# Partition-major token numbering for the DRAM row table and the expert partial sums, with new pacing of the final read-back

A Trainium2 kernel in raw Bass, reviewed for correctness before it was run.

## The reference

~~~python
import numpy as np
import jax
import jax.numpy as jnp
def _softmax(x, axis=-1):
    return jax.nn.softmax(x, axis=axis)
def _gelu(x):
    return jax.nn.gelu(x, approximate=True)
def _silu(x):
    return jax.nn.silu(x)
def _sigmoid(x):
    return jax.nn.sigmoid(x)
def _layernorm(x, axis=-1, eps=1e-05):
    m = jnp.mean(x, axis=axis, keepdims=True)
    v = jnp.var(x, axis=axis, keepdims=True)
    return (x - m) / jnp.sqrt(v + eps)
def _scatter_add(tgt, idx, src, axis=0):
    return tgt.at[idx].add(src)
def _segment_sum(src, seg, n):
    return jax.ops.segment_sum(src, seg, n)
kernel_name = 'mk_metaformer_d1_conv_nhwc512_r4_4f874f'
def setup_inputs(seed: int=0):
    np.random.seed(seed)
    _w = jnp.asarray
    def _rec_inputs():
        import jax
        import jax.numpy as jnp
        _gk = jax.random.key(seed)
        x = -0.0003929 + 0.9999 * jax.random.normal(jax.random.fold_in(_gk, 1), (8, 16, 16, 128), jnp.float32)
        return x
    x = _rec_inputs()
    def _L0_conv_setup():
        import jax, jax.numpy as jnp
        import numpy as np
        HEADS = 8
        DIM_HEAD = 16
        LN_EPS = 1e-05
        def _layernorm(x, gamma, beta):
            mu = jnp.mean(x, axis=-1, keepdims=True)
            var = jnp.mean(jnp.square(x - mu), axis=-1, keepdims=True)
            return (x - mu) * jax.lax.rsqrt(var + LN_EPS) * gamma + beta
        key = jax.random.key(seed)
        k1, k2 = jax.random.split(key)
        B, L, W, C = (8, 16, 16, 128)
        inner = HEADS * DIM_HEAD
        x = jax.random.normal(k1, (B, L, W, C), dtype=jnp.float32)
        w_qkv = jax.random.normal(k2, (C, 3 * inner), dtype=jnp.float32) * 0.02
        q_gamma = jnp.ones((DIM_HEAD,), dtype=jnp.float32)
        q_beta = jnp.zeros((DIM_HEAD,), dtype=jnp.float32)
        k_gamma = jnp.ones((DIM_HEAD,), dtype=jnp.float32)
        k_beta = jnp.zeros((DIM_HEAD,), dtype=jnp.float32)
        return {'x': x, 'w_qkv': w_qkv, 'q_gamma': q_gamma, 'q_beta': q_beta, 'k_gamma': k_gamma, 'k_beta': k_beta}
    _L0_conv_all = _L0_conv_setup()
    _L0_conv_in = {k: v for k, v in _L0_conv_all.items() if k in ('w_qkv', 'q_gamma', 'q_beta', 'k_gamma', 'k_beta')}
    del _L0_conv_all
    def _L0_ffn_setup():
        import jax, jax.numpy as jnp
        import numpy as np
        DIM = 128
        NE = 8
        TOPK = 2
        CF = 1.2
        HID = 4 * DIM
        B, S = (8, 1024)
        key = jax.random.key(seed)
        ks = jax.random.split(key, 4)
        s = 0.02
        return {'x': jax.random.normal(ks[0], (B, S, DIM), jnp.float32), 'gate_w': jax.random.normal(ks[1], (NE, DIM), jnp.float32) * s, 'gate_b': jnp.zeros((NE,), jnp.float32), 'w1': jax.random.normal(ks[2], (NE, DIM, HID), jnp.float32) * s, 'b1': jnp.zeros((NE, HID), jnp.float32), 'w2': jax.random.normal(ks[3], (NE, HID, DIM), jnp.float32) * s, 'b2': jnp.zeros((NE, DIM), jnp.float32)}
    _L0_ffn_all = _L0_ffn_setup()
    _L0_ffn_in = {k: v for k, v in _L0_ffn_all.items() if k in ('gate_w', 'gate_b', 'w1', 'b1', 'w2', 'b2')}
    del _L0_ffn_all
    return {'x': x, 'L0_conv_w_qkv': _L0_conv_in['w_qkv'], 'L0_conv_q_gamma': _L0_conv_in['q_gamma'], 'L0_conv_q_beta': _L0_conv_in['q_beta'], 'L0_conv_k_gamma': _L0_conv_in['k_gamma'], 'L0_conv_k_beta': _L0_conv_in['k_beta'], 'L0_ffn_gate_w': _L0_ffn_in['gate_w'], 'L0_ffn_gate_b': _L0_ffn_in['gate_b'], 'L0_ffn_w1': _L0_ffn_in['w1'], 'L0_ffn_b1': _L0_ffn_in['b1'], 'L0_ffn_w2': _L0_ffn_in['w2'], 'L0_ffn_b2': _L0_ffn_in['b2']}
def reference(x, L0_conv_w_qkv, L0_conv_q_gamma, L0_conv_q_beta, L0_conv_k_gamma, L0_conv_k_beta, L0_ffn_gate_w, L0_ffn_gate_b, L0_ffn_w1, L0_ffn_b1, L0_ffn_w2, L0_ffn_b2):
    import jax
    import jax.numpy as jnp
    def _L0_conv_ref(x, w_qkv, q_gamma, q_beta, k_gamma, k_beta):
        import jax, jax.numpy as jnp
        import numpy as np
        HEADS = 8
        DIM_HEAD = 16
        LN_EPS = 1e-05
        def _layernorm(x, gamma, beta):
            mu = jnp.mean(x, axis=-1, keepdims=True)
            var = jnp.mean(jnp.square(x - mu), axis=-1, keepdims=True)
            return (x - mu) * jax.lax.rsqrt(var + LN_EPS) * gamma + beta
        B, L, W, C = x.shape
        n = L * W
        xf = x.reshape(B, n, C)
        qkv = xf @ w_qkv
        q, k, v = jnp.split(qkv, 3, axis=-1)
        def to_heads(t):
            return t.reshape(B, n, HEADS, DIM_HEAD).transpose(0, 2, 1, 3)
        q, k, v = (to_heads(q), to_heads(k), to_heads(v))
        q = _layernorm(q, q_gamma, q_beta)
        k = _layernorm(k, k_gamma, k_beta)
        dots = jnp.einsum('bhnd,bhne->bhde', k, v)
        out = jnp.einsum('bhnd,bhde->bhne', q, dots) * (1.0 / n)
        out = out.transpose(0, 2, 1, 3).reshape(B, L, W, HEADS * DIM_HEAD)
        return out
    def _L0_ffn_ref(x, gate_w, gate_b, w1, b1, w2, b2):
        import jax, jax.numpy as jnp
        import numpy as np
        DIM = 128
        NE = 8
        TOPK = 2
        CF = 1.2
        HID = 4 * DIM
        B, S = (8, 1024)
        Bq, Sq, D = x.shape
        T = Bq * Sq
        cap = int(CF * T / NE)
        xf = x.reshape(T, D)
        probs = jax.nn.softmax(xf @ gate_w.T + gate_b, axis=-1)
        topw, topi = jax.lax.top_k(probs, TOPK)
        onehot = jax.nn.one_hot(topi, NE, dtype=topw.dtype)
        w_te = jnp.einsum('tk,tke->te', topw, onehot)
        routed = onehot.sum(axis=1) > 0
        wm = jnp.where(routed, w_te, -1.0)
        sel_w, sel_idx = jax.lax.top_k(wm.T, cap)
        sel_w = jnp.maximum(sel_w, 0.0)
        xg = xf[sel_idx]
        h = jax.nn.gelu(jnp.einsum('ecd,edh->ech', xg, w1) + b1[:, None, :], approximate=False)
        out = jnp.einsum('ech,ehd->ecd', h, w2) + b2[:, None, :]
        weighted = out * sel_w[..., None]
        of = jnp.zeros((T, D), x.dtype).at[sel_idx.reshape(-1)].add(weighted.reshape(-1, D))
        return of.reshape(Bq, Sq, D)
    def _gn(v, G=32, eps=1e-05):
        B_, H_, W_, C_ = v.shape
        g = v.reshape(B_, H_, W_, G, C_ // G)
        m = jnp.mean(g, axis=(1, 2, 4), keepdims=True)
        s = jnp.var(g, axis=(1, 2, 4), keepdims=True)
        return ((g - m) / jnp.sqrt(s + eps)).reshape(v.shape)
    def _ln_c(v, eps=1e-06):
        m = jnp.mean(v, axis=-1, keepdims=True)
        s = jnp.var(v, axis=-1, keepdims=True)
        return (v - m) / jnp.sqrt(s + eps)
    def _ln_t(v, eps=1e-05):
        m = jnp.mean(v, axis=-1, keepdims=True)
        s = jnp.var(v, axis=-1, keepdims=True)
        return (v - m) / jnp.sqrt(s + eps)
    def _to_tokens(v):
        B_, H_, W_, C_ = v.shape
        return v.reshape(B_, H_ * W_, C_)
    def _from_tokens(t, like):
        return t.reshape(like.shape)
    x = x + _L0_conv_ref(_ln_c(x), L0_conv_w_qkv, L0_conv_q_gamma, L0_conv_q_beta, L0_conv_k_gamma, L0_conv_k_beta)
    t = _to_tokens(x)
    t = t + _L0_ffn_ref(_ln_t(t), L0_ffn_gate_w, L0_ffn_gate_b, L0_ffn_w1, L0_ffn_b1, L0_ffn_w2, L0_ffn_b2)
    x = _from_tokens(t, x)
    return x
_drawn_inputs = setup_inputs
def setup_inputs(seed=0):
    import zlib
    import numpy as np
    out = dict(_drawn_inputs(seed))
    spreads = {'L0_conv_q_gamma': (1.0, 0.534),
     'L0_conv_q_beta': (0.0, 0.704),
     'L0_conv_k_gamma': (1.0, 0.2),
     'L0_conv_k_beta': (0.0, 0.8),
     'L0_ffn_gate_b': (0.0, 0.8),
     'L0_ffn_b1': (0.0, 0.8),
     'L0_ffn_b2': (0.0, 0.434)}
    factors = {'L0_ffn_gate_w': 2.836, 'L0_ffn_w1': 5.593, 'L0_ffn_w2': 5.106}
    for name, (base, spread) in spreads.items():
        noise = np.random.default_rng([zlib.crc32(name.encode()), seed]).standard_normal(out[name].shape)
        drawn = base * np.exp(spread * noise) if base else spread * noise
        out[name] = jnp.asarray(drawn.astype(out[name].dtype))
    for name, factor in factors.items():
        out[name] = (out[name] * factor).astype(out[name].dtype)
    return out
~~~

## The kernel before

This version passed the check below.

Parts that the change does not touch are left out, as marked.

~~~python
from contextlib import ExitStack
import numpy as np
import concourse.bass as bass
from concourse import mybir
F32 = mybir.dt.float32
F16 = mybir.dt.float16
BF16 = mybir.dt.bfloat16
U16 = mybir.dt.uint16
U32 = mybir.dt.uint32
ALU = mybir.AluOpType
ACT = mybir.ActivationFunctionType
AX = mybir.AxisListType.X
P = 128
HEADS, DH = 8, 16
TOPK = 2
CAP_FACTOR = 1.2
LN_C_EPS, LN_H_EPS, LN_T_EPS = 1e-6, 1e-5, 1e-5
HALF_BITS, DIGIT_BITS = 15, 3
def build(nc, x, w_qkv, q_gamma, q_beta, k_gamma, k_beta, gate_w, gate_b, w1, b1, w2, b2, out):
    B, L, W, C = x.shape
    N = L * W
    T = B * N
    E, _, HID = w1.shape
    NT = T // P
    TPB = N // P
    HC = HID // P
    CAP = int(CAP_FACTOR * T / E)
    CHUNKS = [(c * P, min(P, CAP - c * P)) for c in range(-(-CAP // P))]
    NC = len(CHUNKS)
    LAST, HALF = NC - 1, P // 2
    assert CHUNKS[LAST][1] <= HALF and E % 2 == 0
    TE = NT * E
    ROW = C + 2 * E
    SPILL = (2 + E) * T
    MAJ = 32
    SUB = P // MAJ
    CM = NC * SUB
    GROUPS = ((0, 2), (2, 4), (4, 8))
    PER_PAIR = 2 * NC + 1
    PER_HALF = HALF_BITS // DIGIT_BITS
    ROUNDS = [(half, HALF_BITS - DIGIT_BITS * (i + 1)) for half in range(2) for i in range(PER_HALF)]
    NR = len(ROUNDS)
    CAND = 2 ** DIGIT_BITS - 1
    FAR = 4096.0
    CUTS = (0, 3 * NT // 8, 3 * NT // 4, NT)
    GATHERS_AFTER = (10, 3, 4, 3)
    QUARTERS = [(q * NT // 4, (q + 1) * NT // 4) for q in range(4)]
    X_PARTS = [(0, 1), (1, 2), (2, B // 2), (B // 2, B)]
    def part_of(b):
        return next(n for n, (_, end) in enumerate(X_PARTS) if b < end)
    assert C == P and TE == P and HEADS * DH == C
    x_d = x.rearrange("b l w c -> (b l w) c").rearrange("(t p) c -> p t c", p=P)
    out_rows = out.rearrange("b l w c -> (b l w) c")
    out_d = out_rows.rearrange("(t p) c -> p t c", p=P)
    table = nc.dram_tensor("table", [T, ROW], F32, kind="Internal").ap()
    table_d = table.rearrange("(t p) c -> p t c", p=P)
    parts = nc.dram_tensor("parts", [SPILL + (E // 2 + 1) * P, C], F32, kind="Internal").ap()
    parts_d = parts[0:2 * T, :].rearrange("(k t p) c -> p k t c", k=2, p=P)
    parts_flat = parts[0:2 * T, :].rearrange("(p t) c -> p (t c)", p=P)
    with ExitStack() as ctx:
        def sb(name, shape, dt=F32):
            return ctx.enter_context(nc.sbuf_tensor(name, shape, dt))
        def sem(name):
            return ctx.enter_context(nc.semaphore(name))
        x_sb = sb("x_sb", [P, NT, C])
        wqkv = sb("wqkv", [C, 3 * C])
        vecs = sb("vecs", [P, 4, DH])
        gate_rows = sb("gate_rows", [E, C])
        gate_bias = sb("gate_bias", [P, E])
        b1_rows = sb("b1_rows", [E * HC, P])
        b2_sb = sb("b2_sb", [P, E, C])
        w1_sb = sb("w1_sb", [C, E, HID])
        w2_sb = sb("w2_sb", [P, E, HC, C])
        ident = sb("ident", [P, P])
        ones = sb("ones", [P, P])
        head_mask = sb("head_mask", [P, P])
        sqrt_first = sb("sqrt_first", [P, 1])
        head_mean = sb("head_mean", [P, P])
        upto = sb("upto", [P, P], BF16)
        warm_rhs = sb("warm_rhs", [P, 512], BF16)
        ones16 = sb("ones16", [P, P], BF16)
        minus16 = sb("minus16", [P, P], BF16)
        minus_far = sb("minus_far", [P, P], BF16)
        spill_id = sb("spill_id", [P, NT, E])
        third_up = sb("third_up", [P, E])
        zeros = sb("zeros", [P, 8 * C])
        token16 = sb("token16", [P, NT], F16)
        iota_maj = sb("iota_maj", [P, MAJ, NT], U16)
        iota_cm = sb("iota_cm", [P, CM, NT], U16)
        fold64 = sb("fold64", [P, P // 2])
        fold32 = sb("fold32", [P, MAJ])
        own_block = sb("own_block", [P, P // MAJ])
        steps_of = sb("steps_of", [P, NR, CAND, E])
        first_cand = sb("first_cand", [P, 3, CAND, E], U16)
        tile_run = sb("tile_run", [P, 2, E, NT])
        expert_run = sb("expert_run", [P, TE])
        spread = sb("spread", [P, SUB, P], F16)
        eps = sb("eps", [P, 2])
        zero1 = sb("zero1", [P, 1])
        col_mean = sb("col_mean", [P, P])
        w_h = sb("w_h", [C, 3 * C])
        w_c = sb("w_c", [C, 3 * C])
        w_sum = sb("w_sum", [C, 2 * HEADS])
        q_rows = sb("q_rows", [1, 2, HEADS, DH])
        q_cols = sb("q_cols", [P, 2])
        kbeta_rows = sb("kbeta_rows", [P, HEADS, DH])
        stat = sb("stat", [P, NT, 6])
        mv = sb("mv", [P, NT, 2])
        eps_var = sb("eps_var", [P, NT])
        std = sb("std", [P, NT])
        rstd = sb("rstd", [P, NT])
        xT = sb("xT", [C, T])
        q_work = sb("q_work", [P, 2, T])
        qT, qsqT = q_work[:, 0, :], q_work[:, 1, :]
        kv = sb("kv", [P, NT, 2 * C])
        ksq = sb("ksq", [P, NT, C])
        kss = sb("kss", [P, NT, HEADS])
        kq_var = sb("kq_var", [P, NT, 2, HEADS])
        kq_std = sb("kq_std", [P, NT, 2, HEADS])
        kq_rstd = sb("kq_rstd", [P, NT, 2, HEADS])
        kn = ksq
        dots = sb("dots", [P, B, P])
        att = sb("att", [P, NT, C])
        xb = sb("xb", [P, NT, C])
        x1 = att
        stat2 = sb("stat2", [P, NT, 6])
        mv2 = sb("mv2", [P, NT, 2])
        std2 = sb("std2", [P, NT])
        rstd2 = sb("rstd2", [P, NT])
        rows = sb("rows", [P, NT, ROW])
        x1T = xT
        shift2 = sb("shift2", [P, NT])
        gate_c = sb("gate_c", [E, C])
        gate_sum = sb("gate_sum", [E, 1])
        gateT = sb("gateT", [C, E])
        b1T = sb("b1T", [P, E * HC])
        logit = sb("logit", [P, NT, E])
        shifted = sb("shifted", [P, NT, E])
        expd = sb("expd", [P, NT, E])
        prob = sb("prob", [P, NT, E])
        g1 = sb("g1", [P, NT, E])
        g2 = sb("g2", [P, NT, E])
        g3 = sb("g3", [P, NT, E])
        g4 = sb("g4", [P, NT, E])
        s1 = sb("s1", [P, NT])
        s2 = sb("s2", [P, NT])
        s3 = sb("s3", [P, NT])
        s4 = sb("s4", [P, NT])
# ... lines 149 to 177 left out
        PAIR_ROWS = 2 * LAST + 1
# ... lines 179 to 183 left out
        wb2 = sb("wb2", [P, 2, NC, C])
        y = q_work[:, :, :].rearrange("p a t -> p (a t)")[:, 0:E * LAST * C].rearrange(
            "p (e n c) -> p e n c", e=E, n=LAST)
        xg_rows = xg.bitcast(U32)
        TAILS = E // 2 + 1
# ... lines 189 to 191 left out
        banks = [ctx.enter_context(nc.psum_tensor(f"bank{i}", [P, 512], F32)) for i in range(8)]
# ... lines 193 to 201 left out
        ps_tails = [banks[0], banks[0], banks[4]]
        ps_cnt = banks[7]
        x_in = [sem(f"x_in{n}") for n in range(len(X_PARTS))]
        wqkv_in, vecs_in, gate_in, b_in, w1_in, w2_in = (sem(n) for n in (
            "wqkv_in", "vecs_in", "gate_in", "b_in", "w1_in", "w2_in"))
        pool_step, dve_step = sem("pool_step"), sem("dve_step")
        ident_ready, const_ready, warm_ready = sem("ident_ready"), sem("const_ready"), sem("warm_ready")
        wh_ready, wv_ready, wmean_done, wc_ready, vec_ready, gatec_ready = (
            sem("wh_ready"), sem("wv_ready"), sem("wmean_done"), sem("wc_ready"), sem("vec_ready"), sem("gatec_ready"))
        rows_ready = sem("rows_ready")
        cols_T, cols_ready, eps_ready = sem("cols_T"), sem("cols_ready"), sem("eps_ready")
        gate_T, b1T_done = sem("gate_T"), sem("b1T_done")
        var_ready, std_ready, rstd_ready = sem("var_ready"), sem("std_ready"), sem("rstd_ready")
        T_done, T_copied = sem("T_done"), sem("T_copied")
        q_done, q_copied, kv_done, kv_copied = sem("q_done"), sem("q_copied"), sem("kv_done"), sem("kv_copied")
        qss_done, kqvar_ready, kqstd_ready, kqrstd_ready, kn_ready = (
            sem("qss_done"), sem("kqvar_ready"), sem("kqstd_ready"), sem("kqrstd_ready"), sem("kn_ready"))
        d_done, dots_ready, o_done, o_used, x1_ready = (
            sem("d_done"), sem("dots_ready"), sem("o_done"), sem("o_used"), sem("x1_ready"))
        var2_ready, std2_ready, shift2_ready, x2_ready = (
            sem("var2_ready"), sem("std2_ready"), sem("shift2_ready"), sem("x2_ready"))
        T1_done, T1_copied, logit_done = sem("T1_done"), sem("T1_copied"), sem("logit_done")
        shifted_ready, exp_ready, routed_ready = sem("shifted_ready"), sem("exp_ready"), sem("routed_ready")
        compared, summed, member_ready, run_done = (
            sem("compared"), sem("summed"), sem("member_ready"), sem("run_done"))
        onehot_ready, grid_done, grid_ready, index_done, index_ready = (
            sem("onehot_ready"), sem("grid_done"), sem("grid_ready"), sem("index_done"), sem("index_ready"))
        pair_gathered = [sem(f"pair_gathered{g}") for g in range(E // 2)]
        gathered = [sem(f"gathered{e}") for e in range(E)]
        xgT_done, xgT_ready, h_done, h_ready, y_done, y_ready = (
            sem("xgT_done"), sem("xgT_ready"), sem("h_done"), sem("h_ready"), sem("y_done"), sem("y_ready"))
        table_out, cleared, weights_ready = sem("table_out"), sem("cleared"), sem("weights_ready")
        search_const, count_const, slot_const = sem("search_const"), sem("count_const"), sem("slot_const")
        pool_started = sem("pool_started")
        zeros_ready, put_early, put_last = sem("zeros_ready"), sem("put_early"), sem("put_last")
        first_in = [sem(f"first_in{q}") for q in range(4)]
        second_in = [sem(f"second_in{q}") for q in range(4)]
        summed_out, out_done = sem("summed_out"), sem("out_done")
        block = ctx.enter_context(nc.Block())
        def img(b):
            return slice(b * TPB, (b + 1) * TPB)
        def cols(b):
            return slice(b * N, (b + 1) * N)
        def xg_chunk(e, c):
            if c < LAST:
                return xg[:, e // 2, e % 2 * LAST + c, :]
            at = e % 2 * HALF
            return xg[at:at + CHUNKS[LAST][1], e // 2, 2 * LAST, :]
        EARLY_PUTS = LAST * (E - 1) + E // 2
        def tail_of(e):
            return (E // 2, 0) if e == E - 1 else (e // 2, e % 2 * HALF)
        def group_of(e):
            return next((e0, e1) for e0, e1 in GROUPS if e0 <= e < e1)
        def index_at(e, c):
            e0, _ = group_of(e)
            return e0 // 2 * PER_PAIR + (e - e0) * NC + c
        def tail_index_at(e):
            e0, e1 = group_of(e)
            return e0 // 2 * PER_PAIR + (e1 - e0) * NC + (e - e0) // 2
        STEPS = B + 5
        def live(b):
            return 0 <= b < B
        @block.sync
        def _(sp):
            for n, (b0, b1_) in enumerate(X_PARTS):
                part = slice(b0 * TPB, b1_ * TPB)
                sp.dma_start(x_sb[:, part, :], x_d[:, part, :]).then_inc(x_in[n], 16)
                if n == 0:
                    sp.dma_start(wqkv[:, :], w_qkv).then_inc(wqkv_in, 16)
                if n == 1:
                    for k, v in enumerate((q_gamma, q_beta, k_gamma, k_beta)):
                        sp.dma_start(vecs[:, k, :], v.partition_broadcast(P)).then_inc(vecs_in, 16)
                    sp.dma_start(gate_rows[:, :], gate_w).then_inc(gate_in, 16)
            sp.dma_start(gate_bias[:, :], gate_b.partition_broadcast(P)).then_inc(gate_in, 16)
            sp.dma_start(b1_rows[:, :], b1.rearrange("e (c p) -> (e c) p", p=P)).then_inc(b_in, 16)
            sp.dma_start(w1_sb[:, :, :], w1.rearrange("e c h -> c e h")).then_inc(w1_in, 16)
            sp.dma_start(w2_sb[:, :, :, :].rearrange("p e c d -> p (e c) d"),
                         w2.rearrange("e (c p) d -> p (e c) d", p=P)).then_inc(w2_in, 16)
            sp.dma_start(b2_sb[:, :, :].rearrange("p e c -> p (e c)"),
                         b2.rearrange("e c -> (e c)").partition_broadcast(P)).then_inc(b_in, 16)
            sp.wait_ge(zeros_ready, 1)
            for n in range(4):
                sp.dma_start(parts_flat[:, n * 8 * C:(n + 1) * 8 * C], zeros[:, :]).then_inc(cleared, 16)
            sp.wait_ge(x2_ready, NT)
            sp.wait_ge(routed_ready, 2)
            sp.dma_start(table_d, rows[:, :, :]).then_inc(table_out, 16)
            sp.wait_ge(table_out, 16)
            sp.wait_ge(cleared, 64)
            sp.wait_ge(put_early, 16 * EARLY_PUTS)
            for q, (t0, t1) in enumerate(QUARTERS):
                sp.dma_start(first_part[:, t0:t1, :], parts_d[:, 0, t0:t1, :]).then_inc(first_in[q], 16)
            sp.wait_ge(put_last, 16 * NC)
            for q, (t0, t1) in enumerate(QUARTERS):
                sp.dma_start(second_part[:, t0:t1, :], parts_d[:, 1, t0:t1, :]).then_inc(second_in[q], 16)
            for q, (t0, t1) in enumerate(QUARTERS):
                sp.wait_ge(summed_out, q + 1)
                sp.dma_start(out_d[:, t0:t1, :], x1[:, t0:t1, :]).then_inc(out_done, 16)
            sp.wait_ge(out_done, 64)
        @block.gpsimd
        def _(pool):
            steps = [0]
            def link(ins):
                steps[0] += 1
                ins.then_inc(pool_step, 1)
                pool.wait_ge(pool_step, steps[0])
            pool.memset(eps[:, 0:1], LN_C_EPS)
            pool.memset(eps[:, 1:2], LN_H_EPS).then_inc(eps_ready, 1)
            pool.memset(warm_rhs[:, :], 0.0).then_inc(warm_ready, 1)
            link(pool.memset(ident[:, :], 0.0))
            pool.affine_select(out=ident[:, :], in_=ident[:, :], compare_op=ALU.not_equal, fill=1.0,
                               base=0, pattern=[[-1, P]], channel_multiplier=1).then_inc(ident_ready, 1)
            pool.memset(col_mean[:, :], 1.0 / C)
            link(pool.memset(ones[:, :], 1.0))
            hm = head_mask[:, :].rearrange("p (h d) -> p h d", d=DH)
            link(pool.affine_select(out=hm, in_=ones[:, :].rearrange("p (h d) -> p h d", d=DH),
                                    compare_op=ALU.is_ge, fill=0.0, base=0,
                                    pattern=[[-DH, HEADS], [0, DH]], channel_multiplier=1))
            link(pool.affine_select(out=hm, in_=hm, compare_op=ALU.is_ge, fill=0.0, base=DH - 1,
                                    pattern=[[DH, HEADS], [0, DH]], channel_multiplier=-1))
            pool.tensor_scalar(head_mean[:, :], head_mask[:, :], 1.0 / N, None, ALU.mult).then_inc(const_ready, 1)
            def search_constants():
                pool.memset(ones16[:, :], 1.0)
                pool.memset(minus16[:, :], -1.0)
                pool.memset(best[:, :, 0, :], 0.0)
                link(pool.memset(expert_run[:, :], 1.0))
                pool.memset(expert_run[:, :].rearrange("p (t e) -> p t e", e=E)[:, :, 0:1], 0.0)
                pool.memset(best[:, PER_HALF + 1, 0, :], 1.0)
                for r, (half, shift) in enumerate(ROUNDS):
                    unit = 2 ** shift if half or shift == 0 else 2 ** (shift - 1)
                    ins = pool.iota(steps_of[:, r, :, :], [[unit, CAND], [0, E]], base=unit, channel_multiplier=0,
                                    allow_small_or_imprecise_dtypes=True)
                for k, (unit, base) in enumerate(((2 ** (HALF_BITS - DIGIT_BITS - 1), 0), (2 ** (HALF_BITS - DIGIT_BITS), 0),
                                                  (2 ** (HALF_BITS - DIGIT_BITS), 1))):
                    ins = pool.iota(first_cand[:, k, :, :], [[unit, CAND], [0, E]], base=unit + base, channel_multiplier=0,
                                    allow_small_or_imprecise_dtypes=True)
                ins.then_inc(search_const, 1)
            def count_constants():
                link(pool.memset(upto[:, :], 0.0))
                pool.affine_select(out=upto[:, :], in_=upto[:, :], compare_op=ALU.is_ge, fill=-1.0,
                                   base=0, pattern=[[1, P]], channel_multiplier=-1)
                link(pool.memset(minus_far[:, :], 0.0))
                pool.affine_select(out=minus_far[:, :], in_=minus_far[:, :], compare_op=ALU.not_equal, fill=-FAR,
                                   base=0, pattern=[[-1, P]], channel_multiplier=1)
                link(pool.memset(tile_run[:, :, :, :], 1.0))
                pool.memset(tile_run[:, :, :, 0:1], 0.0).then_inc(count_const, 1)
            def slot_constants():
                pool.iota(first_rows[:, :], [[0, 1]], base=0, channel_multiplier=1)
                pool.iota(token16[:, :], [[P, NT]], base=0, channel_multiplier=1, allow_small_or_imprecise_dtypes=True)
                pool.iota(iota_cm[:, :, :], [[1, CM], [0, NT]], base=0, channel_multiplier=0, allow_small_or_imprecise_dtypes=True)
                pool.iota(iota_maj[:, :, :], [[1, MAJ], [0, NT]], base=0, channel_multiplier=0,
                          allow_small_or_imprecise_dtypes=True).then_inc(slot_const, 1)
            def fold_constants():
                pool.memset(spread[:, :, :], 0.0)
                link(pool.affine_select(out=own_block[:, :], in_=ones[:, 0:P // MAJ], compare_op=ALU.is_ge, fill=0.0, base=0,
                                        pattern=[[-MAJ, P // MAJ]], channel_multiplier=1))
                pool.affine_select(out=own_block[:, :], in_=own_block[:, :], compare_op=ALU.is_ge, fill=0.0, base=MAJ - 1,
                                   pattern=[[MAJ, P // MAJ]], channel_multiplier=-1)
                link(pool.tensor_tensor(fold64[:, :], ident[:, 0:P // 2], ident[:, P // 2:P], ALU.add))
                link(pool.tensor_tensor(fold32[:, :], fold64[:, 0:MAJ], fold64[:, MAJ:2 * MAJ], ALU.add))
                for b in range(SUB):
                    ins = pool.tensor_copy(spread[:, b, b * MAJ:(b + 1) * MAJ], fold32[:, :])
                ins.then_inc(slot_const, 1)
            def scale_k(b):
                def by_head(a):
                    return a.rearrange("p t (h d) -> p t h d", d=DH)
                pool.wait_ge(kv_copied, 4 * b + 2)
                pool.wait_ge(kqrstd_ready, b + 1)
                link(pool.tensor_tensor(by_head(kn[:, img(b), :]), by_head(kv[:, img(b), 0:C]),
                                        kq_rstd[:, img(b), 0, :].unsqueeze(3).broadcast_to([P, TPB, HEADS, DH]), ALU.mult))
                pool.tensor_tensor(by_head(kn[:, img(b), :]), by_head(kn[:, img(b), :]),
                                   vecs[:, 2, :].unsqueeze(1).unsqueeze(1).broadcast_to([P, TPB, HEADS, DH]),
                                   ALU.mult).then_inc(kn_ready, 1)
            def residual(b):
                pool.wait_ge(o_used, b + 1)
                pool.tensor_tensor(x1[:, img(b), :], att[:, img(b), :], xb[:, img(b), :], ALU.add).then_inc(x1_ready, 1)
            pool.memset(zeros[:, :], 0.0).then_inc(zeros_ready, 1)
            pool.memset(y_tail[:, :, :], 0.0)
            pool.iota(tail_rows[:, :], [[P, TAILS]], base=SPILL, channel_multiplier=1)
            pool.iota(third_up[:, :], [[T, E]], base=3 * T, channel_multiplier=0, allow_small_or_imprecise_dtypes=True)
            pool.iota(spill_id[:, :, :], [[P, NT], [T, E]], base=2 * T, channel_multiplier=1,
                      allow_small_or_imprecise_dtypes=True)
            search_constants()
            pool.wait_ge(vecs_in, 64)
            pool.tensor_copy(kbeta_rows[:, :, :],
                             vecs[:, 3, :].unsqueeze(1).broadcast_to([P, HEADS, DH])).then_inc(vec_ready, 1)
            count_constants()
            slot_constants()
            for s in range(STEPS):
                if live(s - 3):
                    residual(s - 3)
                if live(s - 1):
                    scale_k(s - 1)
            fold_constants()
            def gather(e, c):
                pool.wait_ge(index_ready, 2 * GROUPS.index(group_of(e)) + (1 if c < LAST else 2))
                if c < LAST:
                    pool.indirect_dma_start(
                        out=xg_chunk(e, c), out_offset=None, in_=table,
                        in_offset=bass.IndirectOffsetOnAxis(ap=index[:, index_at(e, c):index_at(e, c) + 1], axis=0)).then_inc(gathered[e], 16)
                else:
                    pool.indirect_dma_start(
                        out=xg[:, e // 2, 2 * LAST, :], out_offset=None, in_=table,
                        in_offset=bass.IndirectOffsetOnAxis(ap=index[:, tail_index_at(e):tail_index_at(e) + 1], axis=0)
                    ).then_inc(pair_gathered[e // 2], 16)
            def put(e):
                done = put_last if e == E - 1 else put_early
                if e == 0:
                    pool.wait_ge(cleared, 64)
                for c in range(LAST):
                    at = e % 2 * LAST + c
                    pool.wait_ge(y_ready, NC * e + c + 1)
                    pool.indirect_dma_start(
                        out=parts, out_offset=bass.IndirectOffsetOnAxis(
                            ap=xg_rows[:, e // 2, at, C + E + e:C + E + e + 1], axis=0),
                        in_=y[:, e, c, :], in_offset=None).then_inc(done, 16)
                if e % 2 == 1 or e == E - 2:
                    tail, _ = tail_of(e)
                    n = HALF if e >= E - 2 else P
                    pool.wait_ge(y_ready, NC * (e + 1))
                    pool.indirect_dma_start(
                        out=parts, out_offset=bass.IndirectOffsetOnAxis(ap=tail_rows[0:n, tail:tail + 1], axis=0),
                        in_=y_tail[0:n, tail, :], in_offset=None).then_inc(done, 16)
            pool.wait_ge(table_out, 16)
            pool.indirect_dma_start(out=first_gather, out_offset=None, in_=table,
                                    in_offset=bass.IndirectOffsetOnAxis(ap=first_rows[:, 0:1], axis=0)
                                    ).then_inc(pool_started, 16)
            pool.wait_ge(pool_started, 16)
            order = []
            for e in range(0, E, 2):
                order += [(e, c) for c in range(LAST)] + [(e + 1, LAST)] + [(e + 1, c) for c in range(LAST)]
            assert sum(GATHERS_AFTER) == len(order)
            done = 0
            for e in range(-1, E):
                if e >= 0:
                    put(e)
                n = GATHERS_AFTER[e + 1] if e + 1 < len(GATHERS_AFTER) else 0
                for next_e, c in order[done:done + n]:
                    gather(next_e, c)
                done += n
        @block.scalar
        def _(act):
            def copy_xT(b):
                act.wait_ge(T_done, b + 1)
                act.activation(xT[:, cols(b)], ps_T[:, 0:N], ACT.Copy).then_inc(T_copied, 1)
            def token_std(b):
                act.wait_ge(var_ready, b + 1)
                act.activation(std[:, img(b)], mv[:, img(b), 1], ACT.Sqrt, bias=eps[:, 0:1]).then_inc(std_ready, 1)
            act.wait_ge(eps_ready, 1)
            act.activation(sqrt_first[:, :], eps[:, 0:1], ACT.Sqrt)
            act.wait_ge(wqkv_in, 16)
            act.activation(w_h[:, 2 * C:3 * C], wqkv[:, 2 * C:3 * C], ACT.Copy).then_inc(wv_ready, 1)
            copy_xT(0)
            token_std(0)
            act.wait_ge(vecs_in, 64)
            act.activation(q_rows[:, :, :, :], vecs[0:1, 0:2, :].unsqueeze(2).broadcast_to([1, 2, HEADS, DH]),
                           ACT.Copy).then_inc(rows_ready, 1)
            act.wait_ge(cols_T, 1)
            act.activation(q_cols[:, :], ps_small[:, 0:2], ACT.Copy).then_inc(cols_ready, 1)
            act.wait_ge(cols_ready, 1)
            for s in range(STEPS):
                if live(s + 1):
                    copy_xT(s + 1)
                if live(s + 1):
                    token_std(s + 1)
                if live(s):
                    act.wait_ge(q_done, s + 1)
                    act.activation(qsqT[:, cols(s)], ps_q[:, 0:N], ACT.Square).then_inc(q_copied, 1)
                    act.activation(qT[:, cols(s)], ps_q[:, 0:N], ACT.Copy, scale=q_cols[:, 0:1]).then_inc(q_copied, 1)
                if live(s - 1):
                    act.wait_ge(kqvar_ready, s)
# ... lines 472 to 511 left out
        def _(dve):
# ... lines 513 to 630 left out
            def beside_counts(r):
# ... lines 632 to 649 left out
                if r == 7:
                    dve.tensor_tensor(rows_index, choice[:, :, :], spill_id[:, :, :], ALU.add).then_inc(routed_ready, 1)
                if r == 8:
                    dve.wait_ge(b1T_done, 1)
# ... lines 654 to 704 left out
            def onehot_tok(g, t0=0, t1=NT):
# ... lines 706 to 710 left out
                dve.tensor_tensor(oh_tok[:, e0:e1, :, t0:t1].rearrange("p e n t -> p (e n) t"),
                                  oh_cm[:, e0:e1, :, t0:t1].rearrange("p e n t -> p (e n) t"),
                                  token16[:, t0:t1].unsqueeze(1).broadcast_to([P, m * CM, n]), ALU.mult)
            def onehot_maj(g, t0=0, t1=NT):
                e0, e1 = GROUPS[g]
# ... lines 716 to 742 left out
            def weigh_bias(e):
                at, last = e % 2 * HALF, CHUNKS[LAST][1]
                tail = slice(at, at + last)
                mine = slice(e % 2 * LAST, (e % 2 + 1) * LAST)
                dve.wait_ge(xgT_done, e + 1)
                if e >= 2:
                    dve.wait_ge(y_ready, NC * (e - 1))
                slot_of, to = tail_of(e)
                dve.tensor_copy(tail_rows[to:to + last, slot_of:slot_of + 1],
                                xg_rows[tail, e // 2, 2 * LAST, C + E + e:C + E + e + 1])
                dve.tensor_tensor(wb2[:, e % 2, 0:LAST, :], b2_sb[:, e, :].unsqueeze(1).broadcast_to([P, LAST, C]),
                                  xg[:, e // 2, mine, C + e:C + e + 1].broadcast_to([P, LAST, C]), ALU.mult)
                link(dve.tensor_scalar(wb2[tail, e % 2, LAST, :], b2_sb[tail, e, :], xg[tail, e // 2, 2 * LAST, C + e:C + e + 1],
                                       None, ALU.mult))
            def tokens_out(e):
                for c, (_, n) in enumerate(CHUNKS):
                    at = e % 2 * HALF if c == LAST else 0
                    own = slice(at, at + n)
                    dve.wait_ge(y_done, NC * e + c + 1)
                    slot_of, to = tail_of(e)
                    target = y[:, e, c, :] if c < LAST else y_tail[to:to + n, slot_of, :]
                    dve.scalar_tensor_tensor(target, ps_ys[(NC * e + c) % 2][own, 0:C],
                                             xg_chunk(e, c)[:, C + e:C + e + 1], wb2[own, e % 2, c, :],
# ... lines 766 to 799 left out
        def _(pe):
            def keep_warm(bank, times, width=512):
                for _ in range(times):
                    pe.matmul(bank[:, 0:width], warm_rhs[:, 0:P], warm_rhs[:, 0:width], start=True, stop=True)
            def transpose_x(b):
                pe.wait_ge(x_in[part_of(b)], 16)
# ... lines 806 to 812 left out
            def project(b):
# ... lines 814 to 816 left out
                else:
                    pe.wait_ge(q_copied, 2 * b)
                pe.matmul(ps_q[:, 0:N], w_c[:, 0:C], xT[:, cols(b)], start=True, stop=True).then_inc(q_done, 1)
                if b >= 1:
                    pe.wait_ge(kv_copied, 4 * b)
                for i in range(TPB):
                    t = b * TPB + i
                    ins = pe.matmul(ps_kv[:, i * 2 * C:(i + 1) * 2 * C], xT[:, t * P:(t + 1) * P],
                                    w_c[:, C:3 * C], start=True, stop=True)
                ins.then_inc(kv_done, 1)
            def sum_q(b):
# ... lines 828 to 832 left out
                for i in range(TPB):
                    t = b * TPB + i
                    ins = pe.matmul(ps_qss[:, i * HEADS:(i + 1) * HEADS], qsqT[:, t * P:(t + 1) * P],
                                    head_mask[:, ::DH], start=True, stop=True)
                ins.then_inc(qss_done, 1)
            def correlate(b):
# ... lines 839 to 851 left out
            def attend(b):
# ... lines 853 to 856 left out
                for i in range(TPB):
                    t = b * TPB + i
                    pe.matmul(ps_o[:, i * P:(i + 1) * P], qT[:, t * P:(t + 1) * P], dots[:, b, :],
                              start=True, stop=True)
                pe.matmul(ps_o[:, TPB * P:TPB * P + P], q_cols[:, 1:2].broadcast_to([P, P]), dots[:, b, :],
                          start=True, stop=True).then_inc(o_done, 1)
            def transpose_x1(b):
                pe.wait_ge(x1_ready, b + 1)
# ... lines 865 to 869 left out
            def gate(b):
                pe.wait_ge(T1_copied, b + 1)
                for i in range(TPB):
                    t = b * TPB + i
                    ins = pe.matmul(ps_logit[:, t * E:(t + 1) * E], x1T[:, t * P:(t + 1) * P], gateT[:, :],
                                    start=True, stop=True)
                ins.then_inc(logit_done, 1)
            pe.wait_ge(warm_ready, 1)
# ... lines 878 to 882 left out
            pe.wait_ge(const_ready, 1)
            pe.matmul(ps_T1[:, 0:3 * C], col_mean[:, :], w_h[:, :], start=True, stop=True).then_inc(wmean_done, 1)
            transpose_x(1)
            pe.wait_ge(rows_ready, 1)
# ... lines 887 to 925 left out
            pe.wait_ge(member_ready, 1)
            pe.matmul(ps_run, upto[:, :], member[:, :, :, :].rearrange("p k e t -> p (k e t)"), start=True, stop=False)
            pe.matmul(gt, minus_far[:, :], member[:, 0, :, :].rearrange("p e t -> p (e t)"), start=False, stop=False)
            keep_warm(ps_kv, 1)
            pe.wait_ge(member_ready, 2)
            pe.matmul(ps_run, ones16[:, :], members[:, :, :, :].rearrange("p k e t -> p (k e t)"), start=False, stop=False)
            pe.matmul(gt.rearrange("p (e t) -> p e t", e=E), minus16[:, :], all_gt, start=False, stop=False)
            pe.matmul(eq.rearrange("p (e t) -> p e t", e=E), ones16[:, :], all_gt, start=False, stop=True).then_inc(run_done, 1)
            keep_warm(ps_kv, 10)
            def find_tokens(g, t0=0, t1=NT):
# ... lines 936 to 945 left out
            def spread_tokens(g):
# ... lines 947 to 955 left out
                for odd in range(2):
                    half = slice(odd * HALF, (odd + 1) * HALF)
                    for b in range(SUB // 2):
                        ins = pe.matmul(ps_tails[g][half, 0:m // 2], spread[0:MAJ * m, b, 0:HALF],
                                        grid[g][0:MAJ * m, b, odd::2, LAST], start=(b == 0), stop=(b == SUB // 2 - 1))
                ins.then_inc(index_done, 1)
            def tokens_in(e):
                pe.wait_ge(gathered[e], 16 * LAST)
                pe.wait_ge(pair_gathered[e // 2], 16)
                if e >= 1:
                    pe.wait_ge(xgT_ready, e)
                for c, (at, n) in enumerate(CHUNKS):
                    rows_at = e % 2 * HALF if c == LAST else 0
                    own = slice(rows_at, rows_at + n)
                    ins = pe.transpose(ps_x[:, at:at + n], xg_chunk(e, c)[:, 0:C], ident[own, own])
                ins.then_inc(xgT_done, 1)
            def up_chunk(e, c):
                if e >= 1:
                    pe.wait_ge(h_ready, HC * (e - 1) + c + 1)
                pe.matmul(ps_h[c][:, 0:CAP], w1_sb[:, e, c * P:(c + 1) * P], xgT[:, e % 2, :],
                          start=True, stop=True).then_inc(h_done, 1)
            def up(e):
                pe.wait_ge(xgT_ready, e + 1)
                for c in range(HC):
                    up_chunk(e, c)
            def down_chunk(e, k):
                if NC * e + k >= 2:
                    pe.wait_ge(y_ready, NC * e + k - 1)
                at, n = CHUNKS[k]
                y_at = e % 2 * HALF if k == LAST else 0
                for c in range(HC):
                    if k == 0:
# ... lines 988 to 1010 left out
_INS = ['x', 'L0_conv_w_qkv', 'L0_conv_q_gamma', 'L0_conv_q_beta', 'L0_conv_k_gamma', 'L0_conv_k_beta',
        'L0_ffn_gate_w', 'L0_ffn_gate_b', 'L0_ffn_w1', 'L0_ffn_b1', 'L0_ffn_w2', 'L0_ffn_b2']
def kernel(**inputs):
# ... lines 1014 to 1019 left out
    for name in _INS:
        a = _np.ascontiguousarray(inputs[name])
        arrays[f"in_{name}_dram"] = a
        args.append(nc.dram_tensor(f"in_{name}_dram", a.shape, _mybir.dt.from_np(a.dtype), kind="ExternalInput").ap())
    shape = inputs['x'].shape
    out = nc.dram_tensor("out_0_dram", shape, _mybir.dt.float32, kind="ExternalOutput").ap()
# ... lines 1026 to 1029 left out
~~~

## The change

The change renumbers tokens in the two internal DRAM tensors so that each SBUF partition owns a contiguous run of rows: token (p, t) becomes row `p * NT + t` instead of `t * P + p`. The table store and the quarter-by-quarter reads of `parts` then move long contiguous runs instead of short rows. The index constants `token16` and `spill_id` follow the same numbering. The last two quarters of the first-part read are also held until the last expert's two full chunks have been scattered, so that this traffic does not delay those scatters.

~~~diff
--- before.py
+++ after.py
@@ -52,11 +52,11 @@
     x_d = x.rearrange("b l w c -> (b l w) c").rearrange("(t p) c -> p t c", p=P)
     out_rows = out.rearrange("b l w c -> (b l w) c")
     out_d = out_rows.rearrange("(t p) c -> p t c", p=P)
     table = nc.dram_tensor("table", [T, ROW], F32, kind="Internal").ap()
-    table_d = table.rearrange("(t p) c -> p t c", p=P)
+    table_d = table.rearrange("(p t) c -> p t c", p=P)
     parts = nc.dram_tensor("parts", [SPILL + (E // 2 + 1) * P, C], F32, kind="Internal").ap()
-    parts_d = parts[0:2 * T, :].rearrange("(k t p) c -> p k t c", k=2, p=P)
+    parts_d = parts[0:2 * T, :].rearrange("(k p t) c -> p k t c", k=2, p=P)
     parts_flat = parts[0:2 * T, :].rearrange("(p t) c -> p (t c)", p=P)
     with ExitStack() as ctx:
         def sb(name, shape, dt=F32):
             return ctx.enter_context(nc.sbuf_tensor(name, shape, dt))
@@ -288,8 +288,10 @@
             sp.wait_ge(table_out, 16)
             sp.wait_ge(cleared, 64)
             sp.wait_ge(put_early, 16 * EARLY_PUTS)
             for q, (t0, t1) in enumerate(QUARTERS):
+                if q == 2:
+                    sp.wait_ge(put_last, 16 * LAST)
                 sp.dma_start(first_part[:, t0:t1, :], parts_d[:, 0, t0:t1, :]).then_inc(first_in[q], 16)
             sp.wait_ge(put_last, 16 * NC)
             for q, (t0, t1) in enumerate(QUARTERS):
                 sp.dma_start(second_part[:, t0:t1, :], parts_d[:, 1, t0:t1, :]).then_inc(second_in[q], 16)
@@ -345,9 +347,9 @@
                 link(pool.memset(tile_run[:, :, :, :], 1.0))
                 pool.memset(tile_run[:, :, :, 0:1], 0.0).then_inc(count_const, 1)
             def slot_constants():
                 pool.iota(first_rows[:, :], [[0, 1]], base=0, channel_multiplier=1)
-                pool.iota(token16[:, :], [[P, NT]], base=0, channel_multiplier=1, allow_small_or_imprecise_dtypes=True)
+                pool.iota(token16[:, :], [[1, NT]], base=0, channel_multiplier=NT, allow_small_or_imprecise_dtypes=True)
                 pool.iota(iota_cm[:, :, :], [[1, CM], [0, NT]], base=0, channel_multiplier=0, allow_small_or_imprecise_dtypes=True)
                 pool.iota(iota_maj[:, :, :], [[1, MAJ], [0, NT]], base=0, channel_multiplier=0,
                           allow_small_or_imprecise_dtypes=True).then_inc(slot_const, 1)
             def fold_constants():
@@ -377,9 +379,9 @@
             pool.memset(zeros[:, :], 0.0).then_inc(zeros_ready, 1)
             pool.memset(y_tail[:, :, :], 0.0)
             pool.iota(tail_rows[:, :], [[P, TAILS]], base=SPILL, channel_multiplier=1)
             pool.iota(third_up[:, :], [[T, E]], base=3 * T, channel_multiplier=0, allow_small_or_imprecise_dtypes=True)
-            pool.iota(spill_id[:, :, :], [[P, NT], [T, E]], base=2 * T, channel_multiplier=1,
+            pool.iota(spill_id[:, :, :], [[1, NT], [T, E]], base=2 * T, channel_multiplier=NT,
                       allow_small_or_imprecise_dtypes=True)
             search_constants()
             pool.wait_ge(vecs_in, 64)
             pool.tensor_copy(kbeta_rows[:, :, :],
~~~

## The check

The check is the build for the chip, then a run in the instruction-level simulator with its race detector on. The run must end, and the outputs must be finite and agree with the reference within bounds. The ways it can end:

A. it passes
B. a data race: two accesses to the same memory (SBUF, PSUM or DRAM) that nothing orders, a PSUM bank conflict among them
C. a semaphore race: a wait that different increments can meet, or an increment or clear that is not ordered with a wait and can change what the wait sees
D. deadlock or hang: instructions wait on each other for ever, whether the build finds the cycle, the simulator stops, or the run times out
E. NaN or inf turns up in an output or on the way
F. wrong values: finite, but they differ from the reference by more than the check allows
G. a read of memory that was never written or still holds another tile's data, or an access out of bounds
H. the build refuses the kernel: no space, an operand or instruction that the hardware rules do not allow, or a check of the builder such as low-precision accumulation
I. the chip stops the program with an error

## The review, before the run

**Numbering.** `x_sb`, `x1` and `out_d` keep "(t p) c", so SBUF cell (p, t) is still token t*128+p of the image. Only the internal name changes.
- `table_d` puts `rows[p, t]` at row 16p+t.
- `token16` is now `[[1, NT]]` with multiplier NT, which is 16p+t.
- `spill_id` is 2T + 16p + t + eT.
- `parts_d` reads row kT + 16p + t.

All four agree. `first_part` and `second_part` therefore land on the same (p, t) as `x1`.

**Ranges and dtypes.** T = 2048, so ids run from 0 to 2047, exact in F16 as before. Row ids stay below 20480 + 640, exact in fp32. An empty slot still yields index 0, which is cell (0, 0) under both numberings. Capacity ranking uses `upto`, `tile_run` and `members` over (p, t) and never reads ids, so ties break as before.

**Shapes.** The table store is 16·144 floats per partition, contiguous on both sides. A quarter read is a 2 KiB run per partition. `parts_flat` only writes zeros over rows 0..2T, so its layout is irrelevant. `first_rows` reads table rows 0..127, all written before `table_out` reaches 16.

**DRAM ordering.**
- Gathers follow `pool.wait_ge(table_out, 16)`.
- Puts follow `cleared` at 64.
- First-part reads follow `put_early` at 16·18. The count is 14 full chunks for e = 0..6 plus tails at e = 1, 3, 5, 6, which is 18.
- The earlier version already read the first part while expert 7's puts were in flight and passed, so those puts evidently go only to rows at or above T. The renumbering keeps each id inside its block of T rows.
- Second-part reads still wait for `put_last` at 48.

**Deadlock.** The new wait needs expert 7's first two puts, hence `y_ready` from the vector engine. It would hang only if that engine waited on `first_in[2]` before finishing `tokens_out(7)`. `tokens_out` runs all chunks in one loop, and adding the parts belongs after it. That code is not shown, so a small doubt remains.

**The place that deserves the least trust** is `sp.wait_ge(put_last, 16 * LAST)`.
- `put(7)` issues three indirect DMAs on `put_last`: c = 0, c = 1 and the tail, each adding 16, for a total of 48.
- The pool queue waits only on `y_ready` (22, 23, 24) between them. It never waits for an earlier put to finish, so all three can be in flight together.
- The threshold 32 is therefore a partial count. It can be met by c0 + c1, c0 + tail, c1 + tail, or fractions of all three.
- The Trainium skill's page on DMA bandwidth and descriptors says this directly: completions on a queue are not ordered, and when DMAs in flight share a semaphore a later one's increments can fill an earlier one's threshold.
- The tail's increment is also unordered with this wait.

The other visible waits on DMA semaphores take the full total: `cleared` 64, `vecs_in` 64, `put_early` 288, `gathered[e]` 32, `out_done` 64. Reads needed separately have separate semaphores: `x_in[n]`, `first_in[q]`, `second_in[q]`. The split into `put_early` and `put_last` avoids just such a partial wait.

No data depends on the new wait, since it only paces traffic. Values would be right whichever puts satisfied it. A detector that checks semaphore use itself has reason to reject it, whereas one that looks only at memory accesses, or treats the pool queue as in-order, would let it through.

**Numerics.** Nothing changes in the arithmetic.

Chances: A 27%, B 3%, C 61%, D 4%, E 0.5%, F 2.5%, G 1%, H 0.5%, I 0.5%.

Forecast: C

## The result

The version failed with a semaphore race.

~~~text
SemaphoreRace: SP (I-81) waits for semaphore $192 put_last >= 32, which can be met by Pool (I-388) (incremented it to 16), Pool (I-392) (incremented it to 32) and also by Pool (I-392) (incremented it to 32), Pool (I-396) (incremented it to 48): on hardware the wait may pass after either.
~~~

## The repair

A later version passed the same check. Against the failing version:

~~~diff
--- before.py
+++ after.py
@@ -47,21 +47,21 @@
     QUARTERS = [(q * NT // 4, (q + 1) * NT // 4) for q in range(4)]
     X_PARTS = [(0, 1), (1, 2), (2, B // 2), (B // 2, B)]
     def part_of(b):
         return next(n for n, (_, end) in enumerate(X_PARTS) if b < end)
     assert C == P and TE == P and HEADS * DH == C
     x_d = x.rearrange("b l w c -> (b l w) c").rearrange("(t p) c -> p t c", p=P)
     out_rows = out.rearrange("b l w c -> (b l w) c")
     out_d = out_rows.rearrange("(t p) c -> p t c", p=P)
     table = nc.dram_tensor("table", [T, ROW], F32, kind="Internal").ap()
-    table_d = table.rearrange("(p t) c -> p t c", p=P)
+    table_d = table.rearrange("(t p) c -> p t c", p=P)
     parts = nc.dram_tensor("parts", [SPILL + (E // 2 + 1) * P, C], F32, kind="Internal").ap()
-    parts_d = parts[0:2 * T, :].rearrange("(k p t) c -> p k t c", k=2, p=P)
+    parts_d = parts[0:2 * T, :].rearrange("(k t p) c -> p k t c", k=2, p=P)
     parts_flat = parts[0:2 * T, :].rearrange("(p t) c -> p (t c)", p=P)
     with ExitStack() as ctx:
         def sb(name, shape, dt=F32):
             return ctx.enter_context(nc.sbuf_tensor(name, shape, dt))
         def sem(name):
             return ctx.enter_context(nc.semaphore(name))
         x_sb = sb("x_sb", [P, NT, C])
         wqkv = sb("wqkv", [C, 3 * C])
         vecs = sb("vecs", [P, 4, DH])
@@ -228,18 +228,19 @@
             sem("onehot_ready"), sem("grid_done"), sem("grid_ready"), sem("index_done"), sem("index_ready"))
         pair_gathered = [sem(f"pair_gathered{g}") for g in range(E // 2)]
         gathered = [sem(f"gathered{e}") for e in range(E)]
         xgT_done, xgT_ready, h_done, h_ready, y_done, y_ready = (
             sem("xgT_done"), sem("xgT_ready"), sem("h_done"), sem("h_ready"), sem("y_done"), sem("y_ready"))
         table_out, cleared, weights_ready = sem("table_out"), sem("cleared"), sem("weights_ready")
         search_const, count_const, slot_const = sem("search_const"), sem("count_const"), sem("slot_const")
         pool_started = sem("pool_started")
         zeros_ready, put_early, put_last = sem("zeros_ready"), sem("put_early"), sem("put_last")
+        put_end = sem("put_end")
         first_in = [sem(f"first_in{q}") for q in range(4)]
         second_in = [sem(f"second_in{q}") for q in range(4)]
         summed_out, out_done = sem("summed_out"), sem("out_done")
         block = ctx.enter_context(nc.Block())
         def img(b):
             return slice(b * TPB, (b + 1) * TPB)
         def cols(b):
             return slice(b * N, (b + 1) * N)
         def xg_chunk(e, c):
@@ -286,19 +287,19 @@
             sp.wait_ge(routed_ready, 2)
             sp.dma_start(table_d, rows[:, :, :]).then_inc(table_out, 16)
             sp.wait_ge(table_out, 16)
             sp.wait_ge(cleared, 64)
             sp.wait_ge(put_early, 16 * EARLY_PUTS)
             for q, (t0, t1) in enumerate(QUARTERS):
                 if q == 2:
                     sp.wait_ge(put_last, 16 * LAST)
                 sp.dma_start(first_part[:, t0:t1, :], parts_d[:, 0, t0:t1, :]).then_inc(first_in[q], 16)
-            sp.wait_ge(put_last, 16 * NC)
+            sp.wait_ge(put_end, 16)
             for q, (t0, t1) in enumerate(QUARTERS):
                 sp.dma_start(second_part[:, t0:t1, :], parts_d[:, 1, t0:t1, :]).then_inc(second_in[q], 16)
             for q, (t0, t1) in enumerate(QUARTERS):
                 sp.wait_ge(summed_out, q + 1)
                 sp.dma_start(out_d[:, t0:t1, :], x1[:, t0:t1, :]).then_inc(out_done, 16)
             sp.wait_ge(out_done, 64)
         @block.gpsimd
         def _(pool):
             steps = [0]
@@ -342,19 +343,19 @@
                 pool.affine_select(out=upto[:, :], in_=upto[:, :], compare_op=ALU.is_ge, fill=-1.0,
                                    base=0, pattern=[[1, P]], channel_multiplier=-1)
                 link(pool.memset(minus_far[:, :], 0.0))
                 pool.affine_select(out=minus_far[:, :], in_=minus_far[:, :], compare_op=ALU.not_equal, fill=-FAR,
                                    base=0, pattern=[[-1, P]], channel_multiplier=1)
                 link(pool.memset(tile_run[:, :, :, :], 1.0))
                 pool.memset(tile_run[:, :, :, 0:1], 0.0).then_inc(count_const, 1)
             def slot_constants():
                 pool.iota(first_rows[:, :], [[0, 1]], base=0, channel_multiplier=1)
-                pool.iota(token16[:, :], [[1, NT]], base=0, channel_multiplier=NT, allow_small_or_imprecise_dtypes=True)
+                pool.iota(token16[:, :], [[P, NT]], base=0, channel_multiplier=1, allow_small_or_imprecise_dtypes=True)
                 pool.iota(iota_cm[:, :, :], [[1, CM], [0, NT]], base=0, channel_multiplier=0, allow_small_or_imprecise_dtypes=True)
                 pool.iota(iota_maj[:, :, :], [[1, MAJ], [0, NT]], base=0, channel_multiplier=0,
                           allow_small_or_imprecise_dtypes=True).then_inc(slot_const, 1)
             def fold_constants():
                 pool.memset(spread[:, :, :], 0.0)
                 link(pool.affine_select(out=own_block[:, :], in_=ones[:, 0:P // MAJ], compare_op=ALU.is_ge, fill=0.0, base=0,
                                         pattern=[[-MAJ, P // MAJ]], channel_multiplier=1))
                 pool.affine_select(out=own_block[:, :], in_=own_block[:, :], compare_op=ALU.is_ge, fill=0.0, base=MAJ - 1,
                                    pattern=[[MAJ, P // MAJ]], channel_multiplier=-1)
@@ -374,19 +375,19 @@
                                    vecs[:, 2, :].unsqueeze(1).unsqueeze(1).broadcast_to([P, TPB, HEADS, DH]),
                                    ALU.mult).then_inc(kn_ready, 1)
             def residual(b):
                 pool.wait_ge(o_used, b + 1)
                 pool.tensor_tensor(x1[:, img(b), :], att[:, img(b), :], xb[:, img(b), :], ALU.add).then_inc(x1_ready, 1)
             pool.memset(zeros[:, :], 0.0).then_inc(zeros_ready, 1)
             pool.memset(y_tail[:, :, :], 0.0)
             pool.iota(tail_rows[:, :], [[P, TAILS]], base=SPILL, channel_multiplier=1)
             pool.iota(third_up[:, :], [[T, E]], base=3 * T, channel_multiplier=0, allow_small_or_imprecise_dtypes=True)
-            pool.iota(spill_id[:, :, :], [[1, NT], [T, E]], base=2 * T, channel_multiplier=NT,
+            pool.iota(spill_id[:, :, :], [[P, NT], [T, E]], base=2 * T, channel_multiplier=1,
                       allow_small_or_imprecise_dtypes=True)
             search_constants()
             pool.wait_ge(vecs_in, 64)
             pool.tensor_copy(kbeta_rows[:, :, :],
                              vecs[:, 3, :].unsqueeze(1).broadcast_to([P, HEADS, DH])).then_inc(vec_ready, 1)
             count_constants()
             slot_constants()
             for s in range(STEPS):
                 if live(s - 3):
@@ -416,19 +417,19 @@
                         out=parts, out_offset=bass.IndirectOffsetOnAxis(
                             ap=xg_rows[:, e // 2, at, C + E + e:C + E + e + 1], axis=0),
                         in_=y[:, e, c, :], in_offset=None).then_inc(done, 16)
                 if e % 2 == 1 or e == E - 2:
                     tail, _ = tail_of(e)
                     n = HALF if e >= E - 2 else P
                     pool.wait_ge(y_ready, NC * (e + 1))
                     pool.indirect_dma_start(
                         out=parts, out_offset=bass.IndirectOffsetOnAxis(ap=tail_rows[0:n, tail:tail + 1], axis=0),
-                        in_=y_tail[0:n, tail, :], in_offset=None).then_inc(done, 16)
+                        in_=y_tail[0:n, tail, :], in_offset=None).then_inc(put_end if e == E - 1 else done, 16)
             pool.wait_ge(table_out, 16)
             pool.indirect_dma_start(out=first_gather, out_offset=None, in_=table,
                                     in_offset=bass.IndirectOffsetOnAxis(ap=first_rows[:, 0:1], axis=0)
                                     ).then_inc(pool_started, 16)
             pool.wait_ge(pool_started, 16)
             order = []
             for e in range(0, E, 2):
                 order += [(e, c) for c in range(LAST)] + [(e + 1, LAST)] + [(e + 1, c) for c in range(LAST)]
             assert sum(GATHERS_AFTER) == len(order)
~~~

## Which parts matter

Each of these was run through the same check:

- the repair without its part at lines 56 to 58 (from `table_d = table.rearrange("(p t) c -> p t c", p=P)`) of the failing version: gave wrong values ("output 0 (8, 16, 16, 128): relative error 7.030e-01 (under 2e-2 is asked for); farthest at (0, 0, 2, 12): 0.04266133904457092 for -9.703039169311523")
- the repair without its part at lines 295 to 295 (from `sp.wait_ge(put_last, 16 * NC)`) of the failing version: deadlocked ("DeadlockException: Deadlock detected! / simulate(): machine quiescent with 9 timeline(s) still parked — deadlock: /   core 0 I-1232: parked on SemWait { wait: SyncWait { sync_type: semaphore, id: 198, ant_name: Some("second_in0"), wait_mode: sem_ge_imm, wait_value: Some(16), wait_reg: None }, receive_overhead_ns: 7 }")
- the repair without its part at lines 351 to 351 (from `pool.iota(token16[:, :], [[1, NT]], base=0, channel_multiplier=NT, all`) of the failing version: gave wrong values ("output 0 (8, 16, 16, 128): relative error 6.315e-01 (under 2e-2 is asked for); farthest at (0, 0, 2, 12): 0.04266133904457092 for -9.703039169311523")
- the repair without its part at lines 383 to 383 (from `pool.iota(spill_id[:, :, :], [[1, NT], [T, E]], base=2 * T, channel_mu`) of the failing version: gave wrong values ("output 0 (8, 16, 16, 128): relative error 8.530e-01 (under 2e-2 is asked for); farthest at (0, 0, 2, 12): 0.04266133904457092 for -9.703039169311523")
- only the part of the repair at lines 56 to 58 (from `table_d = table.rearrange("(p t) c -> p t c", p=P)`) of the failing version: failed with a semaphore race, as before
- only the part of the repair at lines 237 to 237 (from `first_in = [sem(f"first_in{q}") for q in range(4)]`) of the failing version: failed with a semaphore race, as before

## Why

The fault is one wait, `sp.wait_ge(put_last, 16 * LAST)`, placed before the third first-part read. It waits for part of what the semaphore will receive.

The numbers come from the shapes. T is 2048 and E is 8, so `CAP` is int(1.2 · 2048 / 8) = 307. That gives three chunks, NC = 3 and LAST = 2. In `put(e)` the line `done = put_last if e == E - 1 else put_early` sends only expert 7 to `put_last`.

Expert 7 issues three indirect DMAs in code order: chunk 0, chunk 1 and the tail, each with `.then_inc(done, 16)`. The total is 48, and the new wait asks for 32.

The tool's running counts of 16, 32 and 48 match these three DMAs: I-388 is chunk 0, I-392 chunk 1 and I-396 the tail. In `put(7)` the issuing engine waits only on `y_ready`, at 22, 23 and 24. It never waits on `put_last`, so no DMA is held until an earlier one has landed.

Their increments may therefore mix. By the tool's account the first two can make 32, and so can the second and third. The message names both sets: "on hardware the wait may pass after either". The older wait, `sp.wait_ge(put_last, 16 * NC)`, asks for the whole 48 and has no such choice.

**What the repair does.** It declares `put_end` and moves the expert-7 tail to it with `.then_inc(put_end if e == E - 1 else done, 16)`. `put_last` now receives exactly 32, so the unchanged wait at 32 is a wait for the full total.

The second-part gate becomes `sp.wait_ge(put_end, 16)`. The same instruction stream has already passed `put_last >= 32`, so all three puts are still covered before `second_part` is read. This cures the fault: the wait now means that both full chunks have landed.

**What the runs decide.**
- Keeping the old wait for 48 while the tail goes to `put_end` deadlocks. The wait on `put_last` precedes the second-part reads in SP's code. `put_last` stops at 32, so those reads are never issued, and the tool shows an instruction parked on `second_in0`.
- Declaring `put_end` alone leaves the race, as expected.
- Undoing only the `table_d` and `parts_d` change also leaves the race.

**The numbering.** The repair also returns `table_d`, `parts_d`, `token16` and `spill_id` to tile-major numbering. This has nothing to do with the race. Three runs each kept one of these parts in the failing version's form, and none reported a race. Each gave wrong values, because the ids and the DRAM layout then used different numberings. Each id must move with the layout it addresses: `token16` with `table_d`, and `spill_id` with `parts_d`.

**Not settled.** Keeping the new numbering throughout and adding only `put_end` was not run. The code as printed reads as consistent: every changed part builds on row 16p + t. Simply deleting the new wait was also not run on this version, though the version before had no such wait and passed.

## On a chip

The early pass can happen on a chip: the Trainium skill's page on DMA bandwidth and descriptors says that DMAs in flight on one semaphore can fill each other's count, and reports stale data seen on trn2 from it. In the failing version the damage would probably be limited to timing, because the earlier version read the first part with no such wait and passed in the simulator, and the second-part reads still wait for all 48. That estimate rests on the code and that run; no chip run is shown.

## The review in hindsight

The review was right, and the deciding step was comparing the threshold with the total: "`put(7)` issues three indirect DMAs on `put_last`: c = 0, c = 1 and the tail, each adding 16, for a total of 48." It then checked that the issuing engine waits only on `y_ready` between the puts, and concluded that 32 "can be met by c0 + c1, c0 + tail, c1 + tail, or fractions of all three". The tool's message names two of those sets.

Setting this against the other visible DMA waits, which all take the full total, showed that the new line broke the kernel's own pattern. No run contradicts the numbering check, though none compared the outputs of the new numbering as a whole. It found four places that must agree in pairs, `table_d` with `token16` and `parts_d` with `spill_id`, and found them agreeing; the runs that kept one part in the other form gave wrong values.

The remaining doubt, 27% on a pass, was whether the detector objects to a wait on which no data depends. The result shows that it does.

## What to carry to other kernels

When a new wait is put on an existing DMA semaphore, add up every increment that can have been issued by the time the wait passes, landed or still in flight, and compare the sum with the threshold. When no DMA is held until an earlier one has landed, a threshold below that sum does not say which DMAs have landed, even when they are issued in order from one engine, and here the check rejected it even though the wait seemed only to set the pace. Give the subset its own semaphore, and then change every older wait that counted the old total so that both semaphores are still covered, because a threshold that can no longer be reached deadlocks.
